# A change to a kernel

A Trainium2 kernel in raw Bass. Each change is traced through the code before it is run; then its result is given, and at the end why.

## The inputs

The reference program's inputs, by name, type and shape:

~~~text
L0_attn_x: float32 [16, 512, 128]
L0_attn_Wq: float32 [128, 128]
L0_attn_bq: float32 [128]
L0_attn_Wk: float32 [128, 128]
L0_attn_bk: float32 [128]
L0_attn_Wv: float32 [128, 128]
L0_attn_bv: float32 [128]
L0_attn_Wo: float32 [128, 128]
L0_attn_bo: float32 [128]
L0_ffn_gate_w: float32 [8, 128]
L0_ffn_w1: float32 [8, 512, 128]
L0_ffn_w2: float32 [8, 128, 512]
L0_ffn_w3: float32 [8, 512, 128]
~~~

## The kernel

This version passes the check below. Parts that the changes do not touch are left out, as marked.

~~~python
from contextlib import ExitStack
import numpy as np
import concourse.bass as bass
from concourse import mybir
P = 128
NB, L, D = 16, 512, 128
NH = 16
DK = D // NH
NT = NB * L
QC = L // P
HG = 4
NG = NH // HG
VW = 32
PARTS = 3
KR = PARTS * PARTS * DK
KPLANES = 2 * PARTS
MB = 3
MR = 2
E, F = 8, 512
FC = F // P
HALVES = 2
TK = HALVES * P
REGION = NT + TK
FULL = 2 * NT // TK - (E - 1)
TILES = FULL + (2 * NT - FULL * TK) // P + E - 1
ROUTED = NB - 3
FIRST = 2 * ROUTED * L // TK - (E - 1)
ROW = 132
# ... lines 29 to 34 left out
def layer(nc, xT, x, wqT, wkT, wvT, woT, bq, bk, bv, bo, gateT, w1T, w3T, w2T, out):
# ... lines 36 to 38 left out
    k_parts_d = nc.dram_tensor("k_parts_d", [2, KPLANES, DK, NH * L], bf16).ap()
    y_d = nc.dram_tensor("y_d", [2 * NT, D], f32).ap()
    rows_d = nc.dram_tensor("rows_d", [E * REGION + E * TK, ROW], f32).ap()
# ... lines 42 to 45 left out
    with ctx:
        def sb(name, shape, dt=f32):
            return ctx.enter_context(nc.sbuf_tensor(name + "_sb", shape, dt))
        def sem(name):
            return ctx.enter_context(nc.semaphore(name))
        regions = [sb(f"region{n}", [P, E * F]) for n in range(4)]
        QS = [regions[n][:, :].bitcast(bf16).rearrange("p (h q) -> p h q", h=NH) for n in (0, 1)]
        KS = [regions[n][:, :].bitcast(bf16).rearrange("p (h q) -> p h q", h=NH) for n in (2, 3)]
        W1, W3, W2 = regions[0], regions[2], regions[1]
        pt_flat = [sb(f"probs{n}", [P, HG * QC * L]) for n in range(2)]
        PT = [t[:, :].rearrange("p (j c q) -> p j c q", j=HG, c=QC) for t in pt_flat]
# ... lines 57 to 70 left out
        maxima_sb = [sb(f"{n}_maxima", [P, MB, L], bf16) for n in "qk"]
        QM, KM = ([t[:, n, :] for n in range(MB)] for t in maxima_sb)
        full = [sb(f"full_{n}", [P, L]) for n in "qk"]
        qk_parts = [sb(f"{n}_parts", [P, PARTS, L], bf16) for n in "qk"]
        VE = [sb(f"values{n}", [P, QC, NH, VW]) for n in range(2)]
        notkey0 = sb("notkey0", [P, 1])
        warm = sb("warm", [P, 1])
        rowmax = [sb(f"rowmax{n}", [P, HG * QC]) for n in range(2)]
        negmax = [sb(f"negmax{n}", [HG * QC, P]) for n in range(2)]
        negmax_parts = [sb(f"negmax_parts{n}", [HG * QC, MR, P], bf16) for n in range(2)]
        TN = sb("TN", [P, NG, L // VW, VW])
        recips = sb("recips", [P, 3, NG * QC * HG])
        T1, T2 = (sb(n, [P, NG, L // VW, DK]) for n in ("T1", "T2"))
        attn = sb("attn", [P, L // VW, NG, DK])
# ... lines 85 to 109 left out
        XE = [sb(f"sent{n}", [P, QC, 2, ROW]) for n in range(2)]
        padrow = sb("padrow", [P, ROW])
# ... lines 112 to 130 left out
        mx_ps = psum("mx_ps", HG)
# ... lines 132 to 137 left out
        XG = [values_flat[:, n * HALVES * ROW:(n + 1) * HALVES * ROW].rearrange("p (w r) -> p w r", w=HALVES)
              for n in range(RING)]
        parts_flat = [t[:, :, :].rearrange("p t q -> p (t q)").bitcast(f32) for t in qk_parts]
        XGT = [parts_flat[1][:, n * TK:(n + 1) * TK] for n in range(2)]
        XB = [QM[0].bitcast(f32), QM[1].bitcast(f32),
              values_flat[:, RING * HALVES * ROW:RING * HALVES * ROW + TK], parts_flat[1][:, 2 * TK:3 * TK]]
        BRING = len(XB)
        at = 0
        SG = [carve(0, at + n * FC * TK, FC * TK).rearrange("p (c q) -> p c q", c=FC) for n in range(2)]
        at += 2 * FC * TK
        HH = [carve(0, at + n * FC * TK, FC * TK).rearrange("p (c q) -> p c q", c=FC) for n in range(2)]
        at += 2 * FC * TK
        YO = [carve(0, at + n * TK, TK).rearrange("p (w d) -> p w d", w=HALVES) for n in range(YRING)]
        W1T, W3T = ([t[:, :] for t in ts] for ts in (xT_sb, full))
        up_ps, lin_ps = (mx_ps[:, 2 * n:2 * n + 2, :].rearrange("p k (c q) -> p (k c) q", q=TK) for n in range(2))
# ... lines 153 to 159 left out
        Y0, Y1 = ([carve3(FRING * k + n) for n in range(FRING)] for k in range(2))
        RES = [carve3(2 * FRING + n) for n in range(RRING)]
        sum_ps = [mx_ps[:, n, :] for n in range(4)]
        s_weights_qk, s_weights_qk_last = sem("weights_qk"), 16 * 2
        s_biases_qk = sem("biases_qk")
        s_weights, s_weights_last = sem("weights"), 16 * 8
        s_const, s_woh = sem("constants"), sem("halved_wo")
        s_pre, s_logits, s_mags = sem("gate_sum_step"), sem("logits_done"), sem("magnitudes_done")
        s_ones, s_const_dve = sem("rows_of_ones"), sem("constants_dve")
        s_pool_const, s_warm = sem("pool_constant"), sem("functions_loaded")
        s_xT, s_x = [sem(f"xT_loaded{n}") for n in range(2)], sem("x_loaded")
        s_split, s_split_step = sem("qk_split"), sem("qk_split_step")
        s_k0_split, s_k0_step = sem("first_k_split"), sem("first_k_split_step")
# ... lines 173 to 178 stand in the diff
        s_m_loaded = [sem(f"m_loaded{n}") for n in range(2)]
        s_ring_ready, s_ring_done = sem("ring_ready"), sem("ring_done")
        s_pv_ready, s_acc_drained = sem("pv_ready"), sem("acc_drained")
        s_norm, s_at = sem("norm_step"), sem("attn_transposed")
        s_xb, s_ysum = sem("x_plus_bo"), sem("residual_sum")
        s_ln, s_rstd = sem("ln_step"), sem("rstd_done")
        s_rt, s_expd, s_offs = sem("route_step"), sem("expd_done"), sem("offsets_step")
        s_sent_step, s_scattered = sem("sent_x"), sem("scattered")
        s_tab, s_tab_done = sem("table_step"), sem("table_done")
        s_ends, s_pad = sem("expert_ends"), sem("padding_stored")
        s_w13, s_w2 = sem("expert_weights_in"), sem("expert_weights_out")
        s_xg = [sem(f"xg_loaded{n}") for n in range(RING)]
        s_xb_in = [sem(f"row_blocks_loaded{n}") for n in range(BRING)]
        s_turned, s_xgt_ready, s_xgt = sem("rows_turned"), sem("xgt_ready"), sem("xgt_drained")
        s_up, s_lin, s_silu, s_h = sem("up_ready"), sem("lin_ready"), sem("silu_done"), sem("h_done")
        s_w_copied = sem("tile_weights_copied")
        s_y_ready, s_y = sem("y_ready"), sem("y_drained")
        s_y_out = [sem(f"y_scattered{n}") for n in range(YRING)]
        s_f_in = [sem(f"final_loaded{n}") for n in range(FRING)]
        s_f_step, s_f_rstd, s_f_sum = sem("final_step"), sem("final_rstd"), sem("final_sum")
        s_f_norm = sem("final_norm")
        s_f_stored = [sem(f"final_stored{n}") for n in range(RRING)]
        s_f_vareps = sem("final_vareps")
        UNITS, STEPS = NB * NG, 2 * QC
        PERIODS = range(-3 * NG, NB * NG)
        def is_unit(u):
            return 0 <= u < UNITS
        def is_seq(b):
# ... lines 207 to 213 stand in the diff
        for p in PERIODS:
            for k in range(STEPS):
                if is_unit(p):
                    ring_at["st", p, 2 * k] = ring_count
                    ring_at["st", p, 2 * k + 1] = ring_count + 1
                    ring_count += 2
                if k == 1 and is_unit(p + 1):
                    ring_at["mT", p + 1] = ring_count
                    ring_count += 1
                if (p, k) in ONCE:
                    ring_at[ONCE[p, k]] = ring_count
# ... lines 225 to 231 stand in the diff
                     (15, 1): ("px", NB - 1)}
        TAIL = ring_count
        for what in TAIL_RING.values():
            ring_at[what] = ring_count
            ring_count += 1
        def half(name):
            return slice(L // 2 * int(name[1]), L // 2 * (int(name[1]) + 1))
        def bank_of(n):
            return ring_ps[n % 3 if n < TAIL else 2][:, 0, :]
        def qk_loaded(u):
            return s_qk_loaded[u % (2 * NG)], UNIT_LOADS * (u // (2 * NG) + 1)
# ... lines 243 to 249 stand in the diff
            return q_parts_d[b % 2, :, :, HG * g * L:HG * (g + 1) * L].rearrange("t d q -> (t d) q")\
                .unsqueeze(1).to_broadcast([PARTS * DK, PARTS, HG * L])
        def score_keys(b, g):
            first = k_parts_d[b % 2, 1:1 + PARTS, :, HG * g * L:HG * (g + 1) * L]
            return bass.AP(first.tensor, first.offset, [[NH * L, PARTS * DK], [DK * NH * L, PARTS], [1, HG * L]])
        def maxima_rows(t, u, j):
            return t[u % MB][VW * j:VW * (j + 1), :]
        def maxima_queries(u, j):
            b, h = u // NG, HG * (u % NG) + j
            return q_parts_d[b % 2, 0:2, :, h * L:(h + 1) * L].rearrange("t d q -> (t d) q")\
                .unsqueeze(1).to_broadcast([2 * DK, 2, L])
        def maxima_keys(u, j):
            b, h = u // NG, HG * (u % NG) + j
            first = k_parts_d[b % 2, 0:2, :, h * L:(h + 1) * L]
            return bass.AP(first.tensor, first.offset, [[NH * L, 2 * DK], [DK * NH * L, 2], [1, L]])
        def split_no(b, which):
            return 2 * b + which - (b > 0)
        def split_done(b, which):
            return (s_k0_split, 1) if (b, which) == (0, 1) else (s_split, split_no(b, which) + 1)
        def halves(t):
            return HALVES if t < FULL else 1
# ... lines 271 to 282 left out
        def _(sp):
            def load_xT(b):
                if is_seq(b - 2):
                    sp.wait_ge(s_ring_ready, ring_at["v1", b - 2] + 1)
                sp.dma_start(xT_sb[b % 2][:, :], xT[:, b * L:(b + 1) * L]).then_inc(s_xT[b % 2], 16)
            load_xT(0)
            for dst, src in ((wq_sb, wqT), (wk_sb, wkT)):
                sp.dma_start(dst[:, :], src).then_inc(s_weights_qk, 16)
            for dst, src in ((wvg_sb[:, 0:D], wvT), (gate_sb[:, :], gateT)):
                sp.dma_start(dst, src).then_inc(s_weights, 16)
            for j in range(HG):
                sp.dma_start(wo_sb[VW * j:VW * (j + 1), :],
                             woT.rearrange("(g j d) n -> j g d n", j=HG, d=DK)[j]).then_inc(s_weights, 16)
            sp.dma_start(bv_sb[:, :], bv.to_broadcast([P, D])).then_inc(s_weights, 16)
            sp.dma_start(bo_sb[:, :], bo.to_broadcast([P, D])).then_inc(s_weights, 16)
            def load_x(b):
                if is_seq(b - 1):
# ... lines 300 to 306 stand in the diff
                def by_head(planes):
                    return planes.rearrange("t d (h q) -> (d h) t q", q=L)
                if which == 0:
                    sp.dma_start(by_head(q_parts_d[b % 2]), qk_parts[0][:, :, :]).then_inc(s_parts_stored[0], 16)
# ... lines 311 to 320 stand in the diff
                    sp.wait_ge(s_mx_ready, QC * (u - MB + 1))
                s_loaded = maxima_in(u)[0]
                for j in range(HG):
                    if u >= MB:
                        sp.dma_start(maxima_rows(QM, u, j), maxima_queries(u, j)).then_inc(s_loaded, 16)
                    sp.dma_start(maxima_rows(KM, u, j), maxima_keys(u, j)).then_inc(s_loaded, 16)
            def load_qk(u):
                b, g = divmod(u, NG)
                if g == 0:
                    for which in range(2):
                        sp.wait_ge(*stored(b, which))
                if is_unit(u - 2 * NG):
                    sp.wait_ge(s_ring_ready, ring_at["st", u - 2 * NG, 15] + 1)
                else:
                    sp.wait_ge(s_ones, b % 2 + 1)
                s_loaded = qk_loaded(u)[0]
                if b > 0:
                    sp.dma_start(score_rows(QS[b % 2], g), score_queries(b, g)).then_inc(s_loaded, 16)
                sp.dma_start(score_rows(KS[b % 2], g), score_keys(b, g)).then_inc(s_loaded, 16)
            def move_negmax(u):
                b, g = divmod(u, NG)
                sp.wait_ge(s_m_split, u + 1)
                for t in range(MR):
                    sp.dma_start(QS[b % 2][KR + t:KR + t + 1, HG * g:HG * (g + 1), :]
                                 .rearrange("o h (c q) -> o (h c) q", c=QC),
                                 negmax_parts[u % 2][:, t, :]).then_inc(s_m_loaded[u % 2], 16)
            def load_weights(u, s_loaded, *weights):
                sp.wait_ge(s_ring_ready, ring_at["st", u, 15] + 1)
                words = slice(E * F // NG * (u % NG), E * F // NG * (u % NG + 1))
                for dst, src in weights:
                    sp.dma_start(dst[:, words], src[:, words]).then_inc(s_loaded, 16)
            for p in PERIODS:
                b, g = divmod(p, NG)
                if is_unit(p + 1):
                    move_negmax(p + 1)
                if g == 1 and is_seq(b - 1):
                    load_x(b - 1)
                if g == 1:
                    if is_seq(b + 2):
                        store_parts(b + 2, 0)
                    if b + 2 == 0:
                        store_parts(0, 1)
                if g == 2 and 2 < b + 3 < NB:
# ... lines 364 to 370 stand in the diff
                if is_unit(p + 5):
                    load_qk(p + 5)
                if p + 4 >= MB and is_unit(p + 4):
                    load_maxima(p + 4)
                if UNITS - 2 * NG < p <= UNITS - NG:
                    load_weights(p - 1, s_w13, (W1, w1T), (W3, w3T))
                elif p > UNITS - NG:
                    load_weights(p - 1, s_w2, (W2, w2T))
            def pad_end(e):
                sp.wait_ge(s_ends, 1)
                end = sp.value_load(end_i[0:1, e:e + 1], min_val=0, max_val=E * REGION - TK)
                sp.dma_start(rows_d[bass.ds(end, P), :], padrow[:, :]).then_inc(s_pad, 16)
            load_x(NB - 1)
            sp.wait_ge(s_scattered, SPARE + SENT * ROUTED)
            sp.wait_ge(s_tab_done, 1)
            sp.wait_ge(s_pv_ready, UNITS - NG)
            sp.wait_ge(s_mx_ready, QC * UNITS)
            def first_row(t):
                return sp.value_load(row0_i[0:1, t:t + 1], min_val=0, max_val=E * REGION + (E - 1) * TK)
            def load_blocks(t):
                if t >= BRING:
                    sp.wait_ge(s_turned, t - BRING + 1)
                elif t == BRING - 1:
                    sp.wait_ge(*stored(NB - 1, 1))
                row = first_row(t)
                for i in range(P // VW):
                    sp.dma_start(XB[t % BRING][VW * i:VW * (i + 1), :].rearrange("s (j r) -> s j r", r=VW),
                                 rows_d[bass.ds(row, TK), VW * i:VW * (i + 1)].rearrange("(j s) r -> s j r", s=VW))\
                      .then_inc(s_xb_in[t % BRING], 16)
            def load_rows(t):
# ... lines 401 to 403 left out
                sp.dma_start(XG[t % RING][:, 0:halves(t), :], rows_d[bass.ds(row, P * halves(t)), :]
                             .rearrange("(w p) r -> p w r", p=P)).then_inc(s_xg[t % RING], 16)
            for t in range(TILES):
# ... lines 407 to 410 left out
                elif t == FIRST:
                    sp.wait_ge(s_scattered, SPARE + SENT * NB)
# ... lines 413 to 440 left out
        def _(pe):
# ... lines 442 to 446 left out
            def maxima(u, c):
# ... lines 448 to 450 left out
                if c == 0:
                    pe.wait_ge(*maxima_in(u))
                q, k = QM[u % MB], KM[u % MB]
                for j in range(HG):
# ... lines 455 to 457 left out
            def scores(u, i):
                b, g = divmod(u, NG)
                h, c = HG * g + i // QC, i % QC
                bank = ring_bank("st", u, i)
                if i == 0:
                    pe.wait_ge(*qk_loaded(u))
                    pe.wait_ge(s_m_loaded[u % 2], 16 * MR * (u // 2 + 1))
                nc.tensor.matmul(bank, KS[b % 2][0:KR + MR, h, P * c:P * (c + 1)],
                                 QS[b % 2][0:KR + MR, h, :], start=True, stop=True).then_inc(s_ring_ready, 1)
            def values(u, c):
                b, g = divmod(u, NG)
                if c == 0:
                    if u > 0:
                        pe.wait_ge(s_acc_drained, u)
                    pe.wait_ge(s_v_step, 3 * (b + 1))
                pe.wait_ge(s_ring_done, ring_at["st", u, (HG - 1) * QC + c] + 1)
                for j in range(HG):
                    last = nc.tensor.matmul(acc_ps[VW * j:VW * (j + 1), 0, :], VE[b % 2][:, c, HG * g + j, :],
                                            PT[u % 2][:, j, c, :], start=(c == 0), stop=(c == QC - 1))
                if c == QC - 1:
                    last.then_inc(s_pv_ready, 1)
            def negmax_to_rows(u):
                bank = ring_bank("mT", u)
                pe.wait_ge(s_mx_done, QC * (u + 1))
                nc.tensor.transpose(bank[0:HG * QC, 0:P], rowmax[u % 2][:, :], ident[:, :])\
                  .then_inc(s_ring_ready, 1)
            def behind(name, b):
                bank = ring_bank(name, b)
                if name in ("q0", "q1", "k0", "k1"):
                    if name == "q0":
# ... lines 488 to 490 left out
                elif name == "gc":
# ... lines 492 to 497 left out
                elif name == "gw":
                    pe.wait_ge(s_ring_done, ring_at["gc", b] + 1)
# ... lines 500 to 502 left out
                elif name in ("v0", "v1"):
# ... lines 504 to 507 left out
                elif name in ("wo0", "wo1"):
                    pe.wait_ge(s_at, b + 1)
                    if b == 0:
                        pe.wait_ge(s_ring_done, ring_at["gw", 0] + 1)
                    for i in range(QC // 2):
                        c = QC // 2 * int(name[2:]) + i
                        last = nc.tensor.matmul(bank[:, (D + E) * i:(D + E) * (i + 1)], attnT[:, P * c:P * (c + 1)],
                                                wog_sb[:, :], start=True, stop=True)
                elif name == "px":
                    pe.wait_ge(s_rt, RT * b + 12)
                    nc.tensor.matmul(bank[:, 0:QC * E], upper[:, :], Hs[:, :, :], start=True, stop=True)
                    last = nc.tensor.matmul(bank[:, QC * E:2 * QC * E], ones[:, :], Hs[:, :, :],
                                            start=True, stop=True)
                last.then_inc(s_ring_ready, 1)
            pe.wait_ge(s_weights_qk, s_weights_qk_last)
            for p in PERIODS:
                b, g = divmod(p, NG)
                for k in range(STEPS):
# ... lines 526 to 533 stand in the diff
                    if k % 2 == 1 and is_unit(p - 1):
                        values(p - 1, c)
                    if is_unit(p):
                        scores(p, 2 * k + 1)
                    if k == 1 and is_unit(p + 1):
                        negmax_to_rows(p + 1)
                    if (p, k) in ONCE:
# ... lines 541 to 547 stand in the diff
                for w in range(halves(t)):
                    last = nc.tensor.transpose(xgt_ps[:, TK * (t % 2) + P * w:TK * (t % 2) + P * (w + 1)],
                                               XG[t % RING][:, w, 0:P], ident[:, :])
                last.then_inc(s_xgt_ready, 1)
            def tile_up(t):
                if t < FULL:
                    pe.wait_ge(s_turned, t + 1)
                else:
                    pe.wait_ge(s_xgt, t - FULL + 1)
                pe.wait_ge(s_w_copied, 2 * t + 1)
                if t >= 1:
                    pe.wait_ge(s_silu, t)
                for c in range(FC):
                    n = P * halves(t)
# ... lines 562 to 573 left out
            def tile_down(t):
# ... lines 575 to 577 left out
                if t == 0:
                    pe.wait_ge(s_w2, 16 * NG)
# ... lines 580 to 582 left out
                for w in range(halves(t)):
                    at = TK * (t % 2) + D * w
# ... lines 585 to 588 left out
            def beside(t, place):
                if t == 0:
                    for c in (0, 1) if place == 0 else (2, 3):
                        values(UNITS - 1, c)
# ... lines 593 to 619 left out
        def _(act):
# ... lines 621 to 633 left out
            def negmax_rows(u):
                if u >= 2:
                    act.wait_ge(s_m_split, u - 1)
                nc.scalar.activation(negmax[u % 2][:, :], ring_bank("mT", u)[0:HG * QC, 0:P], ACT.Copy)\
                  .then_inc(s_ring_done, 1)
            def behind(name, b):
                if name == "gc":
# ... lines 641 to 643 left out
                if name in ("q0", "q1", "k0", "k1"):
                    which = int(name[0] == "k")
                    if b > 0:
                        act.wait_ge(*split_done(b - 1, which))
                    done = nc.scalar.activation(full[which][:, half(name)], bank[:, 0:L // 2], ACT.Identity,
                                                bias=(bq_sb, bk_sb)[which][:, 0:1])
                elif name == "gc":
                    nc.scalar.activation(wvg_sb[:, D:D + E], bank[:, 0:E], ACT.Copy)
                    done = nc.scalar.activation(ysum[:, 0:2, :], bank[:, P:3 * P].rearrange("p (n d) -> p n d", n=2), ACT.Copy)
                elif name == "gw":
                    nc.scalar.activation(wog_sb[:, D:D + E], bank[:, 0:E], ACT.Copy)
                    done = nc.scalar.activation(bog_sb[:, :], bank[:, E:2 * E], ACT.Copy)
                elif name in ("v0", "v1"):
# ... lines 657 to 659 left out
                    if b >= 2:
                        act.wait_ge(s_pv_ready, NG * (b - 1))
                    if b >= 3:
                        act.wait_ge(s_pre, 2 * (b - 2))
                    rows = bank[:, 0:QC // 2 * (D + E)].rearrange("p (c d) -> p c d", c=QC // 2)
                    nc.scalar.activation(xgate[b % 3][:, chunks, :], rows[:, :, D:D + E], ACT.Copy)
                    done = nc.scalar.activation(VE[b % 2][:, chunks, :, DK:2 * DK],
                                                rows[:, :, 0:D].rearrange("p c (h d) -> p c h d", h=NH), ACT.Copy)
                elif name in ("wo0", "wo1"):
                    chunks = slice(QC // 2 * int(name[2:]), QC // 2 * (int(name[2:]) + 1))
                    if b > 0:
                        act.wait_ge(s_ysum, b)
                        act.wait_ge(s_pre, 2 * b)
                    done = nc.scalar.activation(attn_out[:, chunks, :], bank[:, 0:QC // 2 * (D + E)]
                                                .rearrange("p (c d) -> p c d", c=QC // 2), ACT.Copy)
                elif name == "px":
# ... lines 676 to 688 stand in the diff
                    act.wait_ge(s_rt, RT * b)
                nc.scalar.activation(mags[:, :, :], LL[:, 0, :, :], ACT.Abs).then_inc(s_mags, 1)
            def routing_exp(b):
                act.wait_ge(s_rt, RT * b + 8)
                nc.scalar.activation(expd[:, :, :, :], dist[:, :, :, :], ACT.Exp, scale=-1.0).then_inc(s_expd, 1)
            def normed_rows(b, c):
                if c == 0:
                    act.wait_ge(s_rstd, 4 * (b + 1))
                nc.scalar.activation(XE[b % 2][:, c, 0, 0:D], ysum[:, c, :], ACT.Identity, scale=rstd[:, c:c + 1],
                                     bias=shift[:, c:c + 1]).then_inc(s_sent_step, 1)
            for p in PERIODS:
                b, g = divmod(p, NG)
                for k in range(STEPS):
                    if is_unit(p):
                        exp_chunk(p, 2 * k)
                        exp_chunk(p, 2 * k + 1)
                    if k == 1 and is_unit(p + 1):
                        negmax_rows(p + 1)
# ... lines 707 to 721 stand in the diff
                        magnitudes(b - 2)
                    if (g, k) == (0, 6) and is_seq(b - 2):
                        routing_exp(b - 2)
            def copy_weights(t):
                if t >= 2:
                    act.wait_ge(s_lin, t - 1)
                if t == FIRST:
                    act.wait_ge(s_tab_done, 3)
                expert = act.value_load(woff_i[0:1, t:t + 1], min_val=0, max_val=(E - 1) * F)
                for to, held in ((W1T, W1), (W3T, W3)):
                    nc.scalar.activation(to[t % 2], held[:, bass.ds(expert, F)], ACT.Copy, scale=2.0)\
                      .then_inc(s_w_copied, 1)
            def small_tile_in(t):
                act.wait_ge(s_xgt_ready, t - FULL + 1)
                n = P * halves(t)
                nc.scalar.activation(XGT[t % 2][:, 0:n], xgt_ps[:, TK * (t % 2):TK * (t % 2) + n], ACT.Copy)\
                  .then_inc(s_xgt, 1)
            act.wait_ge(s_tab_done, 1)
            act.wait_ge(s_w13, 16 * 2 * NG)
            act.wait_ge(*split_done(NB - 1, 1))
# ... lines 742 to 767 left out
                    last = nc.scalar.activation(RES[b % RRING][:, c, :], sum_ps[b % 4][:, P * c:P * (c + 1)], ACT.Identity,
                                                scale=f_rstd[:, b % 2, c:c + 1], bias=f_shift[:, b % 2, c:c + 1])
                last.then_inc(s_f_norm, 1)
        @block.vector
        def _(dve):
            V = nc.vector
            step_of = [0]
            def cst(ins):
                step_of[0] += 1
                ins.then_inc(s_const_dve, 1)
                dve.wait_ge(s_const_dve, step_of[0])
            two_ones = float(np.array([0x3F803F80], np.uint32).view(np.float32)[0])
            V.memset(regions[2][64:P, :], two_ones).then_inc(s_ones, 1)
            def clear(n):
# ... lines 782 to 787 stand in the diff
            dve.wait_ge(s_const, 1)
            clear(0)
            dve.wait_ge(s_ring_done, ring_at["k1", 0] + 1)
            exact, parts = full[1], qk_parts[1]
            V.tensor_copy(parts[:, 0, :], exact[:, :]).then_inc(s_k0_step, 1)
            dve.wait_ge(s_k0_step, 1)
            V.tensor_tensor(exact[:, :], exact[:, :], parts[:, 0, :], ALU.subtract).then_inc(s_k0_step, 1)
            dve.wait_ge(s_k0_step, 2)
# ... lines 796 to 803 stand in the diff
                    dve.wait_ge(s_ring_ready, ring_at["mT", u - 2] + 1)
                dve.wait_ge(s_mx_ready, n + 1)
                V.tensor_reduce(rowmax[u % 2][:, :].rearrange("p (j c) -> p j c", c=QC)[:, :, c], mx_ps[:, :, :], axis=AXX,
                                op=ALU.max, negate=True).then_inc(s_mx_done, 1)
            def sums_by_query(u):
                b, g = divmod(u, NG)
                if g == 0 and b > 0:
                    dve.wait_ge(s_norm, NORM * (b - 1) + 7)
                dve.wait_ge(s_pv_ready, u + 1)
                V.transpose(TN[:, g, :, :].rearrange("p c v -> p (c v)"), acc_ps[:, 0, :]).then_inc(s_acc_drained, 1)
            SUMS = TN[:, :, :, :].rearrange("p g c v -> p (g c) v")
            def second_sums(b):
                dve.wait_ge(s_acc_drained, NG * (b + 1))
                dve.wait_ge(s_norm, NORM * b)
# ... lines 818 to 839 left out
            def per_chunk(x):
                return x.unsqueeze(2).to_broadcast([P, QC, E])
            def per_choice(x):
                return x.unsqueeze(1).to_broadcast([P, 2, QC, E])
            def route(rb, step):
# ... lines 845 to 874 left out
                elif step == 12:
                    dve.wait_ge(s_mags, rb + 1)
                    done = V.tensor_tensor(factor[:, :, :, :], per_choice(mags[:, :, :]),
                                           top[:, :, :].unsqueeze(3).to_broadcast([P, 2, QC, E]), ALU.max)
# ... lines 879 to 889 left out
                elif step == 16:
                    rt(step)
                    if is_seq(rb - 2):
                        dve.wait_ge(s_scattered, SPARE + SENT * (rb - 1))
# ... lines 894 to 920 left out
            def tile_places(first, last):
                ge, gn = tile_by_expert(first, last)
                which = slice(first, last)
                no = tile_step[:, 0:last - first]
                def by_tile(x):
                    return x.unsqueeze(1).to_broadcast([1, last - first, E])
# ... lines 927 to 929 left out
                tb(V.tensor_tensor(ge, tile_no[:, 0:last - first].unsqueeze(2).to_broadcast([1, last - first, E]),
                                   by_tile(cum), ALU.is_ge))
                tb(V.tensor_reduce(expert[:, which], ge, axis=AXX, op=ALU.add))
                tb(V.tensor_tensor(gn, ge, by_tile(move), ALU.mult))
                tb(V.tensor_reduce(no, gn, axis=AXX, op=ALU.add))
            def tile_rows(first, last, rows):
                which = slice(first, last)
                no = tile_step[:, 0:last - first]
                tb(V.tensor_tensor(no, tile_no[:, 0:last - first], no, ALU.add))
                tb(V.tensor_tensor(no, no, start[:, 0:1].to_broadcast([1, last - first]), ALU.add))
                tb(V.tensor_scalar(row0[:, which], expert[:, which], float(REGION), None, ALU.mult))
                tb(V.scalar_tensor_tensor(out=row0[:, which], in0=no, scalar=float(rows), in1=row0[:, which],
                                          op0=ALU.mult, op1=ALU.add))
                tb(V.tensor_copy(row0_i[:, which], row0[:, which]))
                tb(V.tensor_scalar(woff[:, which], expert[:, which], float(E - 1), float(F), ALU.min, ALU.mult))
                V.tensor_copy(woff_i[:, which], woff[:, which]).then_inc(s_tab_done, 1)
# ... lines 946 to 950 left out
            def first_tables():
                dve.wait_ge(*stored(NB - 1, 0))
# ... lines 953 to 957 left out
                whole_tiles(cnt, TK)
                running_sum()
                tile_places(0, FIRST)
                tile_rows(0, FIRST, TK)
                take(FIRST)
            def full_by_expert():
                tb(V.tensor_tensor(cnt, offs[0:1, QC, :], eoff[0:1, :], ALU.subtract))
                whole_tiles(cnt, TK)
# ... lines 966 to 968 left out
            def rest_by_expert():
                tb(V.tensor_scalar_add(cnt, cnt, float(P - 1)))
                whole_tiles(cnt, P)
                tb(V.tensor_scalar(start, taken, float(HALVES), None, ALU.mult))
                tb(V.tensor_tensor(tiles, tiles, start, ALU.subtract))
                running_sum()
            for p in PERIODS:
                b, g = divmod(p, NG)
                for k in range(STEPS):
# ... lines 978 to 981 left out
                    if is_seq(b - 1):
# ... lines 983 to 993 left out
                    if is_seq(b - 2) and (g, k) in ROUTE:
                        for step in ROUTE[g, k]:
                            route(b - 2, step)
                    if (g, k) == (3, 0) and is_seq(b - 1):
# ... lines 998 to 1000 left out
            def tail(t):
# ... lines 1002 to 1033 left out
                elif t == 26:
                    tile_rows(FIRST, FULL, TK)
# ... lines 1036 to 1043 left out
            def turn_rows(t):
                dve.wait_ge(*blocks_in(t))
                if t == 0:
                    dve.wait_ge(*stored(NB - 1, 1))
# ... lines 1048 to 1051 left out
            for t in range(TILES + 1):
# ... lines 1053 to 1058 left out
                if is_tile(t - 1):
# ... lines 1060 to 1063 left out
                    for w in range(halves(t - 1)):
                        at = TK * ((t - 1) % 2) + D * w
                        row = XG[(t - 1) % RING][:, w, :]
                        last = V.scalar_tensor_tensor(out=YO[(t - 1) % YRING][:, w, :], in0=y_ps[:, at:at + D],
# ... lines 1068 to 1091 left out
        def _(pool):
# ... lines 1093 to 1107 left out
            cst(G.iota(eoff[:, :], pattern=[[REGION // 64, E]], base=0, channel_multiplier=0,
# ... lines 1109 to 1117 left out
            cst(G.memset(padrow[:, :], 0.0))
            cst(G.memset(padrow[:, D:D + 1].bitcast(i32), SKIP))
            G.memset(rank[:, :], 0.0).then_inc(s_const, 1)
            def split_negmax(u):
                pool.wait_ge(s_ring_done, ring_at["mT", u] + 1)
                if u >= 2:
                    pool.wait_ge(s_m_loaded[u % 2], 16 * MR * (u // 2))
                G.tensor_copy(negmax_parts[u % 2][:, 0, :], negmax[u % 2][:, :]).then_inc(s_m_split_step, 1)
                pool.wait_ge(s_m_split_step, u + 1)
                G.tensor_tensor(negmax_parts[u % 2][:, 1, :], negmax[u % 2][:, :], negmax_parts[u % 2][:, 0, :],
                                ALU.subtract).then_inc(s_m_split, 1)
            def split_lead(b, which):
                n = split_no(b, which)
                exact, parts = full[which], qk_parts[which]
# ... lines 1132 to 1137 stand in the diff
            def split_rest(b, which):
                n = split_no(b, which)
                exact, parts = full[which], qk_parts[which]
                pool.wait_ge(s_split_step, 3 * n + 2)
                G.tensor_copy(parts[:, 1, :], exact[:, :]).then_inc(s_split_step, 1)
                pool.wait_ge(s_split_step, 3 * n + 3)
                G.tensor_tensor(parts[:, 2, :], exact[:, :], parts[:, 1, :], ALU.subtract).then_inc(s_split, 1)
            def values_with_bias(b):
                VEb = VE[b % 2]
                pool.wait_ge(s_ring_done, ring_at["v1", b] + 1)
                if b == 0:
                    pool.wait_ge(s_weights, s_weights_last)
                G.tensor_tensor(VEb[:, :, :, 0:DK], VEb[:, :, :, DK:2 * DK],
                                bv_sb[:, :].rearrange("p (h d) -> p h d", h=NH).unsqueeze(1)
                                           .to_broadcast([P, QC, NH, DK]), ALU.add).then_inc(s_v_step, 1)
# ... lines 1153 to 1161 left out
            def by_head(t):
                return t[:, :, :, :].rearrange("p g c d -> p (g c) d")
            def per_head(n):
                return recips[:, n, :].unsqueeze(2).to_broadcast([P, NG * L // VW, DK])
# ... lines 1166 to 1168 left out
            def normalise_second(b):
# ... lines 1170 to 1173 left out
                G.tensor_tensor(by_head(T2), SUMS[:, :, DK:2 * DK], per_head(2), ALU.mult).then_inc(s_norm, 1)
            def normalise_first(b):
                pool.wait_ge(s_norm, NORM * b + 6)
                G.tensor_tensor(by_head(T1), SUMS[:, :, 0:DK], per_head(0), ALU.mult).then_inc(s_norm, 1)
# ... lines 1178 to 1183 left out
            def add_bo(b):
# ... lines 1185 to 1187 left out
                G.tensor_tensor(x_sb[:, :, :], x_sb[:, :, :],
                                bo_sb[:, :].unsqueeze(1).to_broadcast([P, QC, D]), ALU.add).then_inc(s_xb, 1)
# ... lines 1190 to 1199 left out
            def inverse_deviation(b):
# ... lines 1201 to 1203 left out
                if b >= 2:
                    pool.wait_ge(s_scattered, SPARE + SENT * (b - 1))
# ... lines 1206 to 1208 left out
                G.tensor_tensor(pregate[:, :, :], pregate[:, :, :],
                                bog_sb[:, :].unsqueeze(1).to_broadcast([P, QC, E]), ALU.add).then_inc(s_pre, 1)
# ... lines 1211 to 1216 left out
                G.tensor_tensor(LL[:, 0, :, :], pregate[:, :, :],
                                rstd[:, :].unsqueeze(2).to_broadcast([P, QC, E]), ALU.mult).then_inc(s_logits, 1)
# ... lines 1219 to 1231 left out
                if b > 0:
                    pool.wait_ge(s_rt, RT * (b - 1) + 18)
                if b == ROUTED + 1:
                    pool.wait_ge(s_tab_done, 1)
                if b > 0:
                    pool.wait_ge(s_offs, OFFS * b)
                G.tensor_copy(offs[:, 0, :], offs[:, QC, :] if b > 0 else eoff[:, :]).then_inc(s_offs, 1)
                for c in range(QC):
                    pool.wait_ge(s_offs, OFFS * b + 1 + c)
                    G.tensor_tensor(offs[:, c + 1, :], offs[:, c, :], prefix[:, 1, c, :], ALU.add).then_inc(s_offs, 1)
            def scatter(b, s, chunks=range(QC)):
                pool.wait_ge(s_rt, RT * (b + 1))
                pool.wait_ge(s_sent_step, SENT_STEPS * (b + 1))
# ... lines 1245 to 1253 stand in the diff
            def chunk(n):
                return n // QC, range(n % QC, n % QC + 1)
            def scatter_chunk(b, n):
                if is_seq(b):
                    scatter(b, *chunk(n))
            for p in PERIODS:
                b, g = divmod(p, NG)
                if g == 0:
                    beside_reduction(p, 0)
                    if is_seq(b + 2):
                        split_lead(b + 2, 0)
                    beside_reduction(p, 1)
                    if is_unit(p + 1):
                        split_negmax(p + 1)
                    scatter_chunk(b - 3, 0)
                    beside_reduction(p, 2)
                    if is_seq(b + 2):
                        split_rest(b + 2, 0)
# ... lines 1272 to 1277 stand in the diff
                    if is_seq(b - 2):
                        finish_sent(b - 2)
                    scatter_chunk(b - 3, 2)
                    beside_reduction(p, 1)
                    if is_unit(p + 1):
                        split_negmax(p + 1)
                    if is_seq(b - 1):
                        product_of_sums(b - 1)
                    scatter_chunk(b - 3, 3)
                    beside_reduction(p, 2)
                    if is_seq(b - 1):
                        normalise_second(b - 1)
                    beside_reduction(p, 3)
                    if is_seq(b - 1):
                        normalise_first(b - 1)
                    scatter_chunk(b - 3, 4)
                elif g == 2:
                    beside_reduction(p, 0)
                    if is_seq(b - 1):
# ... lines 1297 to 1301 left out
                    if is_seq(b - 2):
                        count_rows(b - 2)
                    beside_reduction(p, 2)
                    if is_seq(b + 2) and b + 2 > 0:
# ... lines 1306 to 1308 left out
                    if is_seq(b - 1):
                        add_bo(b - 1)
                    scatter_chunk(b - 3, 7)
                else:
                    beside_reduction(p, 0)
                    if is_seq(b - 1):
# ... lines 1315 to 1318 left out
                    if is_seq(b + 1):
                        values_with_bias(b + 1)
                    beside_reduction(p, 2)
                    if is_seq(b + 1):
                        values_without_key0(b + 1)
                    beside_reduction(p, 3)
                    if is_seq(b - 1):
# ... lines 1326 to 1401 left out
~~~

## The check

Each version is built for the chip and then run in the instruction-level simulator with its race detector on. The run must end, and the outputs must be finite and agree with the reference within bounds. A version can fail by a data race, a semaphore race, a deadlock, NaN or inf, wrong values, a read of memory that it has not written, or a refusal by the build. The simulator fills memory that was never written with NaN and refuses most reads of bytes that still belong to an earlier tile.

## Change 1, to the kernel above

~~~diff
--- before.py
+++ after.py
@@ -173,6 +173,7 @@
         s_parts_stored, STORES = [sem(f"{n}_parts_stored") for n in "qk"], (16, 16 * 3)
         s_qk_loaded, UNIT_LOADS = [sem(f"qk_loaded{n}") for n in range(2 * NG)], 16 * 2
         s_maxima_in, MAXIMA_LOADS = [sem(f"maxima_operands_loaded{n}") for n in range(MB)], 16 * 2 * HG
+        s_k0_stored = sem("first_k_leading_parts_stored")
         s_v_step = sem("values_without_key0")
         s_mx_ready, s_mx_done = sem("mx_ready"), sem("mx_done")
         s_m_split, s_m_split_step = sem("m_split"), sem("m_split_step")
@@ -207,7 +208,11 @@
             return 0 <= b < NB
         BEHIND = {(0, 3): ("k1", 2), (1, 3): ("v0", 1), (1, 5): ("v1", 1), (1, 7): ("px", -2),
                   (2, 5): ("wo0", -1), (2, 7): ("wo1", -1), (3, 3): ("q0", 3), (3, 5): ("q1", 3), (3, 7): ("k0", 3)}
-        ONCE = {(-2 * NG, 4): ("gc", 0), (-2 * NG + 1, 0): ("gw", 0)}
+        ONCE = {(-2 * NG, 4): ("gc", 0), (-2 * NG + 1, 0): ("gw", 0),
+                (-2, 1): ("q0", 1), (-2, 2): ("q1", 1), (-2, 3): ("v0", 0), (-2, 4): ("v1", 0),
+                (-2, 5): ("k0", 1), (-2, 7): ("k1", 1)}
+        def is_behind(name, b):
+            return is_seq(b) and (name, b) not in ONCE.values()
         ROUTE = {(0, 0): range(0, 3), (0, 2): range(3, 6), (0, 4): range(6, 9), (1, 0): range(9, 10), (1, 4): range(10, 13),
                  (2, 0): range(13, 16), (2, 4): range(16, 19), (3, 0): range(19, 20)}
         ring_at, ring_count = {}, 0
@@ -225,7 +230,7 @@
                     ring_count += 1
                 if (p % NG, k) in BEHIND:
                     name, off = BEHIND[p % NG, k]
-                    if is_seq(p // NG + off):
+                    if is_behind(name, p // NG + off):
                         ring_at[name, p // NG + off] = ring_count
                         ring_count += 1
         TAIL_RING = {(1, 1): ("px", NB - 2), (5, 0): ("wo0", NB - 1), (5, 1): ("wo1", NB - 1),
@@ -243,7 +248,7 @@
         def maxima_in(u):
             return s_maxima_in[u % MB], MAXIMA_LOADS * (u // MB + 1)
         def stored(b, which):
-            return s_parts_stored[which], STORES[which] * (b + 1)
+            return s_parts_stored[which], STORES[which] * (b + 1) - 16 * which
         def score_rows(t, g):
             return t[0:KR, HG * g:HG * (g + 1), :]
         def score_queries(b, g):
@@ -300,7 +305,10 @@
                     sp.wait_ge(s_ysum, b)
                 sp.dma_start(x_sb[:, :, :], x_b[b]).then_inc(s_x, 16)
             def store_parts(b, which):
-                sp.wait_ge(*split_done(b, which))
+                if (b, which) == (0, 1):
+                    sp.wait_ge(s_k0_step, 3)
+                else:
+                    sp.wait_ge(*split_done(b, which))
                 if is_seq(b - 2):
                     for g in range(NG):
                         sp.wait_ge(*qk_loaded(NG * (b - 2) + g))
@@ -311,10 +319,15 @@
                 else:
                     for n, (i, j) in enumerate(((0, 1), (0, 2), (1, 0))):
                         parts = qk_parts[1][:, i:j + 1:j - i, :] if i < j else qk_parts[1][:, i::-1, :]
-                        sp.dma_start(by_head(k_parts_d[b % 2, 2 * n:2 * n + 2]), parts).then_inc(s_parts_stored[1], 16)
+                        if (b, n) == (0, 1):
+                            sp.wait_ge(*split_done(0, 1))
+                        sp.dma_start(by_head(k_parts_d[b % 2, 2 * n:2 * n + 2]), parts)\
+                          .then_inc(s_k0_stored if (b, n) == (0, 0) else s_parts_stored[1], 16)
             def load_maxima(u):
                 b, g = divmod(u, NG)
-                if g == 0:
+                if u == 0:
+                    sp.wait_ge(s_k0_stored, 16)
+                elif g == 0:
                     for which in range(2):
                         sp.wait_ge(*stored(b, which))
                 if u >= MB:
@@ -364,7 +377,7 @@
                     load_xT(b + 3)
                 if g == 3 and 0 < b + 2 < NB:
                     store_parts(b + 2, 1)
-                if (b, g) in ((-2, 2), (-1, 0)):
+                if (b, g) in ((-2, 2), (-1, 2)):
                     load_xT(b + 3)
                 if 0 <= p + 6 < MB:
                     load_maxima(p + 6)
@@ -526,8 +539,8 @@
                     c = k // 2
                     if k % 2 == 0 and is_unit(p + 2):
                         maxima(p + 2, c)
-                        if p + 2 in (0, 1):
-                            for n in range(8):
+                        if p + 2 in (0, 1, 2):
+                            for n in range(8 if p < 0 else 4):
                                 nc.tensor.matmul(acc_ps[:, 0, :], QM[p + 2][:, 0:P], KM[p + 2][:, :], start=True, stop=True)
                     if is_unit(p):
                         scores(p, 2 * k)
@@ -541,7 +554,7 @@
                         behind(*ONCE[p, k])
                     if (g, k) in BEHIND:
                         name, off = BEHIND[g, k]
-                        if is_seq(b + off):
+                        if is_behind(name, b + off):
                             behind(name, b + off)
             def small_tile_in(t):
                 pe.wait_ge(*rows_in(t))
@@ -676,13 +689,9 @@
                     done = nc.scalar.activation(prefix[:, :, :, :], bank[:, 0:2 * QC * E]
                                                 .rearrange("p (s c e) -> p s c e", s=2, c=QC), ACT.Copy)
                 done.then_inc(s_ring_done, 1)
-            def load_first_queries(u):
-                act.wait_ge(*stored(0, 0))
-                act.wait_ge(s_ones, 1)
-                if u < MB:
-                    for j in range(HG):
-                        nc.scalar.dma_start(maxima_rows(QM, u, j), maxima_queries(u, j)).then_inc(maxima_in(u)[0], 16)
-                nc.scalar.dma_start(score_rows(QS[0], u), score_queries(0, u)).then_inc(qk_loaded(u)[0], 16)
+            def load_first_maxima(u):
+                for j in range(HG):
+                    nc.scalar.dma_start(maxima_rows(QM, u, j), maxima_queries(u, j)).then_inc(maxima_in(u)[0], 16)
             def magnitudes(b):
                 act.wait_ge(s_logits, b + 1)
                 if b > 0:
@@ -707,15 +716,18 @@
                     if (p, k) in ONCE:
                         behind(*ONCE[p, k])
                         if ONCE[p, k] == ("gw", 0):
+                            act.wait_ge(*stored(0, 0))
                             for u in (0, 1):
-                                load_first_queries(u)
+                                load_first_maxima(u)
+                        elif ONCE[p, k] == ("k1", 1):
+                            act.wait_ge(s_ones, 1)
+                            load_first_maxima(2)
+                            for u in range(NG):
+                                nc.scalar.dma_start(score_rows(QS[0], u), score_queries(0, u)).then_inc(qk_loaded(u)[0], 16)
                     if (g, k) in BEHIND:
                         name, off = BEHIND[g, k]
-                        if is_seq(b + off):
+                        if is_behind(name, b + off):
                             behind(name, b + off)
-                            if (name, b + off) == ("v1", 0):
-                                for u in (2, 3):
-                                    load_first_queries(u)
                     if g == 0 and k % 2 == 1 and is_seq(b - 2):
                         normed_rows(b - 2, k // 2)
                     if (g, k) == (0, 2) and is_seq(b - 2):
@@ -782,6 +794,7 @@
                 cst(V.memset(VE[n][:, :, :, :], 0.0))
                 cst(V.memset(VE[n][:, :, :, 2 * DK], 1.0))
                 cst(V.memset(VE[n][:, :, :, 2 * DK + 1], 1.0))
+            def finish_clear(n):
                 cst(V.tensor_scalar(VE[n][:, 0, :, 2 * DK + 1], VE[n][:, 0, :, 2 * DK + 1], notkey0[:, 0:1],
                                     None, ALU.mult))
                 cst(V.memset(XE[n][:, :, :, :], 0.0))
@@ -796,8 +809,10 @@
             V.tensor_copy(parts[:, 1, :], exact[:, :]).then_inc(s_k0_step, 1)
             dve.wait_ge(s_k0_step, 3)
             V.tensor_tensor(parts[:, 2, :], exact[:, :], parts[:, 1, :], ALU.subtract).then_inc(s_k0_split, 1)
+            finish_clear(0)
             V.memset(regions[3][64:P, :], two_ones).then_inc(s_ones, 1)
             clear(1)
+            finish_clear(1)
             def maxima(u, c):
                 n = QC * u + c
                 if c == 0 and u >= 2:
@@ -1132,6 +1147,8 @@
                 pool.wait_ge(s_ring_done, ring_at[("q1", "k1")[which], b] + 1)
                 if b > 0:
                     pool.wait_ge(*stored(b - 1, which))
+                if (b, which) == (1, 1):
+                    pool.wait_ge(s_k0_stored, 16)
                 G.tensor_copy(parts[:, 0, :], exact[:, :]).then_inc(s_split_step, 1)
                 pool.wait_ge(s_split_step, 3 * n + 1)
                 G.tensor_tensor(exact[:, :], exact[:, :], parts[:, 0, :], ALU.subtract).then_inc(s_split_step, 1)
@@ -1245,9 +1262,10 @@
                 for c in chunks:
                     G.indirect_dma_start(rows_d, bass.IndirectOffsetOnAxis(ap=pos[b % 2][:, s, c:c + 1], axis=0),
                                          XE[b % 2][:, c, s, :], None).then_inc(s_scattered, 16)
-            r = E * REGION
-            G.dma_start(rows_d[r:r + E * TK, :].rearrange("(e p) w -> p e w", p=P),
-                        padrow[:, :].unsqueeze(1).to_broadcast([P, E * HALVES, ROW])).then_inc(s_scattered, 16)
+            def store_spare_rows():
+                r = E * REGION
+                G.dma_start(rows_d[r:r + E * TK, :].rearrange("(e p) w -> p e w", p=P),
+                            padrow[:, :].unsqueeze(1).to_broadcast([P, E * HALVES, ROW])).then_inc(s_scattered, 16)
             def beside_reduction(p, w):
                 if is_unit(p + 2):
                     pool.wait_ge(s_mx_ready, QC * (p + 2) + w + 1)
@@ -1272,6 +1290,8 @@
                     beside_reduction(p, 3)
                     if is_seq(b + 2) and b + 2 > 0:
                         split_lead(b + 2, 1)
+                    if p == NG:
+                        store_spare_rows()
                     scatter_chunk(b - 3, 1)
                 elif g == 1:
                     beside_reduction(p, 0)
~~~

### Trace

1. Hunks in order.
 - 173: new semaphore `s_k0_stored`.
 - 207: `ONCE` gains q0, q1, k0, k1 of sequence 1 and v0, v1 of sequence 0 at period -2. `is_behind` filters them.
 - 225: ring numbering uses `is_behind`.
 - 243: `stored` is lowered by 16 for keys.
 - 300: the first key store waits `s_k0_step` 3.
 - 311: the store of planes 0 and 1 signals `s_k0_stored`; the next store waits for the third part.
 - 319: `load_maxima(0)` waits only `s_k0_stored`.
 - 364: `load_xT(2)` moves to period -2.
 - 526: warm matmuls into `acc_ps` also at period 0.
 - 541: PE guard uses `is_behind`.
 - 676, 707: ACT loads of QM and QS are regrouped.
 - 782, 796: `clear` is split; `finish_clear` follows the key split.
 - 1132: `split_lead(1, 1)` also waits `s_k0_stored`.
 - 1245, 1272: the spare-row store moves to period NG.

2. Ring order. With NG = 4, period -2 has b = -1, g = 2. The numbering goes st, mT, `ONCE`, `BEHIND` within each k; PE issues scores, `negmax_to_rows`, `ONCE`, `BEHIND`, and ACT follows the same sequence. At p = -2 the only BEHIND entries are wo0 and wo1 of sequence -2, which do not exist. q0(1) would have been numbered at p = -5 (b = -2, g = 3); `is_behind` drops it there in all three places. Numbering and issue agree.

3. Count of `stored`. For b = 0 the key stores on `s_parts_stored[1]` are n = 1 and n = 2, so 32 = 48 - 16. For b = 1 three more make 80 = 96 - 16. At the last sequence, 48*16 - 16 = 752. Each value is the full sum of everything issued to that point, so the counts are right.

4. First store. DVE increments `s_k0_step` after the copy into part 0, after the subtract, and after the copy into part 1, which makes 3. The store n = 0 has (i, j) = (0, 1), slice `0:2:1`, so it reads parts 0 and 1 only. DVE may still be writing part 2, which n = 0 does not touch. For n = 1, slice `0:3:2` reads parts 0 and 2, and `sp.wait_ge(*split_done(0, 1))` precedes it. The sources are covered.

5. Planes by store: n writes planes 2n and 2n+1. So n = 0 writes planes 0, 1 (parts 0, 1); n = 1 writes planes 2, 3 (parts 0, 2); n = 2 writes planes 4, 5 (parts 1, 0). `s_k0_stored` therefore promises planes 0 and 1 and nothing else.

6. Question: does `load_maxima(0)` read only planes 0 and 1? `maxima_keys` takes `k_parts_d[b % 2, 0:2, ...]` for its offset only. The real pattern is `[[NH * L, 2 * DK], [DK * NH * L, 2], [1, L]]`. A row of the tensor is NH*L = 8192 elements and a plane is DK = 8 rows, so `DK * NH * L` is one plane. Index r in 0..15 and n in 0..1 name plane r // 8 + n.
 - r = 0, n = 0: plane 0.
 - r = 7, n = 1: plane 1.
 - r = 8, n = 0: plane 1.
 - r = 15, n = 1: plane 2.
 So 8 of the 32 rows per head come from plane 2. That fits the arithmetic: q part 1 has to meet key parts 1 and 0, and plane 2 is the copy of part 0. The slice `0:2` hides this.

7. Who orders the write of plane 2 before that read? SP at p = -7 (b = -2, g = 1) runs `store_parts(0, 0)` and `store_parts(0, 1)`, issuing all three key stores. At p = -6 it issues `load_xT(1)`, whose wait is skipped since b - 2 = -1, then `load_maxima(0)` through `0 <= p + 6 < MB`. With u = 0 the only wait is `sp.wait_ge(s_k0_stored, 16)`. The removed path waited `stored(0, 1)`, which covered plane 2. The next SP wait on `stored(0, 1)` is in `load_qk(0)` at p = -5, after `load_maxima(0)` and `load_maxima(1)` have been issued, since `load_maxima(p + 6)` precedes `load_qk(p + 5)`.

8. Could the shared SP queue close it? The Trainium skill, on DMA bandwidth and descriptors, says that a DMA reading what an earlier DMA wrote can see stale data even on the same queue, and that only the completion semaphore orders them. The wait on `split_done(0, 1)` came before the n = 1 store was issued, so it says nothing about that store landing. `s_k0_stored` belongs to a different DMA. Hence the n = 1 write of plane 2 in DRAM and the KM loads of units 0 and 1 are unordered. This is a data race on `k_parts_d`, present on every schedule as a missing edge; the read could also meet unwritten DRAM.

9. `load_qk(0)`: `score_keys` starts at plane 1 and spans planes 1 to 5. It waits `stored(0, 1)` = 32 for planes 2 to 5, and plane 1 is covered because SP already waited `s_k0_stored`. `load_maxima(2)` at p = -4 comes after `load_qk(0)`, so it is ordered. Only units 0 and 1 are exposed.

10. Deadlock of the moved projections. Pool at p = -4 blocks in `split_lead(1, 0)` on q1(1), and later `split_lead(1, 1)` on k1(1), both at p = -2. PE needs there xT(1) (loaded at p = -6) and KM, QM of unit 0, issued at p = -6 and by ACT after "gw". SP blocks at p = -3 in `store_parts(1, 0)`, but `load_maxima(2)`, `load_qk(0)` and `load_qk(1)` are already issued. `load_xT(2)` waits v1(0) at k = 4 of p = -2, which depends on none of SP's later work. ACT's k1(1) waits `s_k0_split`, done by DVE early. No cycle shows in the printed lines.

11. ACT loads. "gw" is at p = -7; ACT waits `stored(0, 0)`, whose store needs q1(0) at p = -9 and Pool's split at p = -8, both earlier. QM[2] and QS[0] loads follow k1(1) with `s_ones` 1, and `load_first_maxima(2)` feeds PE at p = 0. The maxima count stays 16*8 per unit: four QM and four KM loads.

12. `finish_clear(0)` now runs after the key split on DVE. ACT's wait for VE[0] lies in left-out lines 657 to 659, so its count against the reordered `s_const_dve` cannot be checked here.

13. Reuse of key parts: `split_lead(1, 1)` waits `stored(0, 1)` and `s_k0_stored`, so all three reads of `qk_parts[1]` end first. Warm matmuls at p = 0 write `acc_ps` ahead of `values(0, 0)` at p = 1 on the same in-order PE, with start set. The spare-row store at p = 4 precedes the first scatter (b = 3, p = 12) on Pool and keeps one increment of 16.

14. Weighing: the certain fault is steps 6 to 8, the KM loads for units 0 and 1 reading plane 2 of `k_parts_d` without any wait on the store that writes it. It arises before the main loop's units and needs no special timing for a detector. A stale or NaN read would be the same fault's consequence. The forecast is a data race.

Verdict before the run: it fails with a data race (chance of passing: 4 in 100).

### Result

The version failed with a data race.

~~~text
RaceCondition: Single-core race (core 0)
READ(k_parts_d) without proper synchronization with prior op WRITE(k_parts_d) that updates k_parts_stored to 16, but this READ only waited on k_parts_stored >= 0. Both are SDMA packets (numbered per (queue, engine) ring, over the whole run, in the order their producers registered them): prior is packets on HWDGE queue of SP (qSPDynamicHW) engines 0,1,2,3,4,5,6,7,8,9,10,11,12,13,14,15 (#13 on engine 0); current is packets on HWDGE queue of SP (qSPDynamicHW) engines 0,1,2,3,4,5,6,7,8,9,10,11,12,13,14,15 (#16 on engine 0): the two DMAs spray these bytes over their engines differently (or the simu [cut]
Prior Instruction I-68 :  SP DMACopy wait:S[first_k_split]>=1 out=[dt.bfloat16@k_parts_d_set+131072:[[512, 128], [65536, 2], [1, 512]]] in=[dt.bfloat16@k_parts_sb_set:[[1536, 128], [1024, 2], [1, 512]]] queue=qSPDynamicHW mode=Copy oob_is_err=True cce_op=AluOpType.bypass single_packet=False ant_dge_precooked=True  update:S[k_parts_stored]+=16
Current Instruction I-72 :  SP DMACopy wait:S[first_k_leading_parts_stored]>=16 out=[dt.bfloat16@k_maxima_sb_set:[[1536, 32], [1, 1], [1, 512]]] in=[dt.bfloat16@k_parts_d_set:[[8192, 16], [65536, 2], [1, 512]]] queue=qSPDynamicHW mode=Copy oob_is_err=True cce_op=AluOpType.bypass single_packet=False ant_dge_precooked=False  update:S[maxima_operands_loaded0]+=16
~~~

## Trying a fix

Steps 6 to 8 found it. I-68, the n = 1 store (offset 131072 = plane 2), races with I-72, KM load, `[[8192, 16], [65536, 2], [1, 512]]`. I-72 waited only `first_k_leading_parts_stored` 16. Plane 2 holds part 0, so storing it early under that semaphore, counted to 32, keeps the early start. The message is cut.

~~~diff
--- before.py
+++ after.py
@@ -320,12 +320,15 @@
                     for n, (i, j) in enumerate(((0, 1), (0, 2), (1, 0))):
                         parts = qk_parts[1][:, i:j + 1:j - i, :] if i < j else qk_parts[1][:, i::-1, :]
+                        planes = k_parts_d[b % 2, 2 * n:2 * n + 2]
                         if (b, n) == (0, 1):
+                            sp.dma_start(by_head(k_parts_d[0, 2:3]), qk_parts[1][:, 0:1, :]).then_inc(s_k0_stored, 16)
                             sp.wait_ge(*split_done(0, 1))
-                        sp.dma_start(by_head(k_parts_d[b % 2, 2 * n:2 * n + 2]), parts)\
+                            planes, parts = k_parts_d[0, 3:4], qk_parts[1][:, 2:3, :]
+                        sp.dma_start(by_head(planes), parts)\
                           .then_inc(s_k0_stored if (b, n) == (0, 0) else s_parts_stored[1], 16)
             def load_maxima(u):
                 b, g = divmod(u, NG)
                 if u == 0:
-                    sp.wait_ge(s_k0_stored, 16)
+                    sp.wait_ge(s_k0_stored, 32)
                 elif g == 0:
                     for which in range(2):
@@ -1149,5 +1152,5 @@
                     pool.wait_ge(*stored(b - 1, which))
                 if (b, which) == (1, 1):
-                    pool.wait_ge(s_k0_stored, 16)
+                    pool.wait_ge(s_k0_stored, 32)
                 G.tensor_copy(parts[:, 0, :], exact[:, :]).then_inc(s_split_step, 1)
                 pool.wait_ge(s_split_step, 3 * n + 1)
~~~

Planes 0, 1 and 2 now land before the wait for 32 passes, and the later store writes only plane 3, which the maxima loads never read. `s_parts_stored[1]` keeps two increments for sequence 0, so `stored` stays right, and Pool's wait covers both early source reads. The one-plane patterns are a small build risk. The larger risk is a hidden fault in the moved projections or in left-out waits; none shows in the printed lines. Chance of passing: 86 in 100.

The patched version passed the check.

The pass confirms that the fault is gone under the check; the patched version was not run on a chip. The patch cures it: plane 2 is stored early and awaited, while the start before the third part stays. It adds one more DMA for sequence 0, and the first load waits for that too. Raising Pool's wait to 32 keeps it at the full count of the semaphore, which now has two stores on it. The reported race does not depend on that wait, and no run tested the raise alone. No other printed place needs mending.

## Why change 1 failed

The rule is the one step 8 takes from the Trainium skill's page on DMA bandwidth and descriptors: a DMA that reads what an earlier DMA wrote is ordered by that DMA's completion semaphore, not by a shared engine or queue. Before the change, `load_maxima(0)` waited `stored(0, 1)`, which counted all three key stores. A chip could therefore read stale keys (not run).

The trace in hindsight. The forecast was right.

Step 6 decided it: it expanded the real access pattern and found 8 of 32 rows per head in plane 2. Steps 7 and 8 then showed no wait on the store of that plane, and refused the shared SP queue as an order.

The result settles unit 0, whose load raises `maxima_operands_loaded0`. Unit 1, which the trace also called exposed, is not named; the raised wait in `load_maxima(0)` precedes its loads on SP, so it is covered in the patched version.

Step 12 rested on left-out lines. Its word "reordered" is loose: `cst` still raises `s_const_dve` in the same order, and for sequence 0 only the steps of `finish_clear(0)` now come after the key split. The patched version keeps that split, and its pass shows no fault there under the check.

To carry over. When a wait on a whole group of stores is narrowed to a semaphore of only some of them, expand the reader's full access pattern, not the slice that supplies its offset, and check that every plane it reaches has its store's completion awaited. One SP queue does not order a DMA's read after an earlier DMA's write.
